# A change to a kernel

A Trainium2 kernel in raw Bass. Each change is traced through the code before it is run; then its result is given, and at the end why.

## The inputs

From the reference program:

~~~python
kernel_name = 'mk_gnn_resnorm_d2_gnn_r32_d7b6f4'
~~~

The reference program's inputs, by name, type and shape:

~~~text
x: float32 [3125, 64]
src: int32 [100000]
dst: int32 [100000]
edge_attr_16: float32 [100000, 16]
L0_gnn_W_att: float32 [64, 16]
L0_gnn_W_i: float32 [64, 64]
L0_gnn_b_i: float32 [64]
L0_gnn_W_j: float32 [64, 64]
L0_gnn_b_j: float32 [64]
L0_gnn_W_v: float32 [64, 64]
L0_gnn_b_v: float32 [64]
L0_gnn_res_dense_W: float32 [3, 64, 64]
L0_gnn_res_dense_b: float32 [3, 64]
L0_gnn_res_res_W: float32 [3, 64, 64]
L0_gnn_res_res_b: float32 [3, 64]
L0_gnn_gate: float32 [64]
L1_gnn_l1_wq: float32 [64, 128]
L1_gnn_l1_bq: float32 [128]
L1_gnn_l1_wk: float32 [64, 128]
L1_gnn_l1_bk: float32 [128]
L1_gnn_l1_wv: float32 [64, 128]
L1_gnn_l1_bv: float32 [128]
L1_gnn_l1_ws: float32 [64, 64]
L1_gnn_l1_bs: float32 [64]
L1_gnn_l2_wq: float32 [64, 128]
L1_gnn_l2_bq: float32 [128]
L1_gnn_l2_wk: float32 [64, 128]
L1_gnn_l2_bk: float32 [128]
L1_gnn_l2_wv: float32 [64, 128]
L1_gnn_l2_bv: float32 [128]
L1_gnn_l2_ws: float32 [64, 64]
L1_gnn_l2_bs: float32 [64]
~~~

## The kernel

This version passes the check below. Parts that the changes do not touch are left out, as marked.

~~~python
from contextlib import ExitStack
import concourse.bass as bass
from concourse import mybir
N = 3125
E = 100000
F = 64
R = 16
P = 125
NT = N // P
EJ = E // P
G = 8
NG = EJ // G
HALF = (NT + 1) // 2
HC = HALF * P
LC = HC // 5
BLK = 2
D = BLK * P
NC = -(-NT // BLK)
ND = NC * D
QC = ND // 10
RING = 5
BANKS = 6
LAG = 3
ACCS = G
BIG = 1e30
FLOOR = -1e20
HEADS = 2
EXP_LN_SET = 6
VW = F + 1
ATT = NC * NT
def build(nc, x, src, dst, edge_attr, W_att, W_i, b_i, W_j, b_j, W_v, b_v, rd_W, rd_b, rr_W, rr_b, gate,
# ... lines 32 to 35 left out
    ALU = mybir.AluOpType
    ACT = mybir.ActivationFunctionType
    AX = mybir.AxisListType.X
    layers = [(wq1, bq1, wk1, bk1, wv1, bv1, ws1, bs1), (wq2, bq2, wk2, bk2, wv2, bv2, ws2, bs2)]
    xj_dram = nc.dram_tensor("xj_rows", [N, F], f32, kind="Internal").ap()
    acc_dram = [nc.dram_tensor(f"message_sums{u}", [N + P, F], f32, kind="Internal").ap() for u in range(ACCS)]
    cnt_dram = nc.dram_tensor("edge_counts", [N * ND + P, 1], f32, kind="Internal").ap()
    cnt_rows = cnt_dram[0:N * ND, :].rearrange("(t p d) o -> p t (d o)", p=P, t=NT)
    log_dram = nc.dram_tensor("log_counts", [NT, P, ND], f32, kind="Internal").ap()
    ctx = ExitStack()
    with ctx:
        ctx.enter_context(nc.allow_non_contiguous_dma(reason="short bias columns"))
        def sb(name, cols, dt=f32):
            return ctx.enter_context(nc.sbuf_tensor(name, [128, cols], dt))
        sems = {}
        def sem(name):
            if name not in sems:
                sems[name] = ctx.enter_context(nc.semaphore(name))
            return sems[name]
        T = sb("scores", 2 * NT * HEADS * D)
# ... lines 56 to 66 left out
        CL = sb("counts_and_logs", 2 * RING * D)
        qct = sb("q_chunk", HEADS * D)
        WL = sb("layer_weights", 2 * (128 + 128 + 192))
        BC = sb("bias_columns", 12)
# ... lines 71 to 73 left out
        halfc = sb("half_column", 1)
        kh = sb("keys16", 2 * G, f16)
        PS = ctx.enter_context(nc.psum_tensor("PS", [128, 8, 512], f32))
        def grid(t, a, off=0, b=None, parts=128):
            return t[0:parts, off:off + a * b].rearrange("p (a b) -> p a b", b=b)
        X = Xt[0:P, :].rearrange("p (j h f) -> p j h f", h=2, f=F)
        X1 = grid(X1t, NT, 0, F, P)
        H = grid(Ht, NT, 0, F, P)
        SK = grid(SKt, NT, 0, F, P)
        BD = grid(SKt, 9, 0, 128)
        BDraw = grid(T, 9, 0, 128)
        xT2 = O1t[:, 0:HC]
        M = kTt[:, 0:HC]
        Z = qTt[:, 0:HC]
        LG = Vt[:, 0:HC]
        XA = hTt[:, 0:HC]
        XJ = T[:, 1200:1200 + HC]
# ... lines 91 to 94 left out
        def take(n):
            at[0] += n
            return at[0] - n
        o = take(EJ)
        src_i = T[0:P, o:o + EJ].bitcast(i32)
# ... lines 100 to 122 left out
        def col(n, parts=P):
            sc[0] += n
            assert sc[0] <= 160
            return small[0:parts, sc[0] - n:sc[0]]
        srcf, dstf, tS, tC, base, sumC, preS, preP = (col(G) for _ in range(8))
        dcur = [col(G).bitcast(i32) for _ in range(2)]
# ... lines 129 to 133 left out
        srch, dsth = kh[0:P, 0:G], kh[0:P, G:2 * G]
        ACC = [grid(T, NT, u * NT * F, F, P) for u in range(ACCS)]
        AGG = X
        Tt = T[0:P, :].rearrange("p (b i h d) -> p b i h d", b=2, i=NT, h=HEADS)
        RM = Rt[0:P, :].rearrange("p (h d) -> p h d", h=HEADS)
        MB = MBt[0:P, :].rearrange("p (h d) -> p h d", h=HEADS)
        Cb = [CL[0:P, r * D:(r + 1) * D] for r in range(RING)]
        Lb = [CL[0:P, (RING + r) * D:(RING + r + 1) * D] for r in range(RING)]
        hT = hTt[0:F + 1, :]
        qT, kT, qc = qTt[:, :], kTt[:, :], qct[:, :]
        V = Vt[0:P, :].rearrange("p (t h c) -> p t h c", t=NT, h=HEADS)
        AO = [hTt[0:VW, :], O1t[0:VW, :]]
        mrow = small[0:P, 160:160 + BLK * HEADS]
        NDn = T[0:P, 0:NT * HEADS * VW].rearrange("p (t h c) -> p t h c", t=NT, h=HEADS)
        rec = T[0:P, 4000:4000 + NT * HEADS].rearrange("p (t h) -> p t h", t=NT)
        att = grid(T, NT * HEADS, 5000, F, P)
        att4 = T[0:P, 5000:5000 + NT * HEADS * F].rearrange("p (t h c) -> p t h c", t=NT, h=HEADS)
        lnsum, lnvar = T[0:P, 9000:9000 + NT], T[0:P, 9100:9100 + NT]
        lnsq = grid(T, NT, 10000, F, P)
        def wq_(l):
            return WL[0:F + 1, l * 448:l * 448 + 128]
        def wk_(l):
            return WL[0:F + 1, l * 448 + 128:l * 448 + 256]
        def wv_(l):
            return WL[0:F + 1, l * 448 + 256:l * 448 + 448]
        pairs = [PS[:, 0:3, 0:500], PS[:, 3:4, 0:P]]
        block_at = [PS[:, j // 4, (j % 4) * P:(j % 4 + 1) * P] for j in range(HALF)]
        node_at = [PS[0:P, j // 4, (j % 4) * 128:(j % 4 + 1) * 128] for j in range(HALF)]
        score_ring = [PS[0:P, r, 0:HEADS * D] for r in range(BANKS)]
        lin5 = PS[:, 0:5, 0:LC]
        def five(v):
            return v.rearrange("p (a b) -> p a b", a=5)
        fe = edge_attr.rearrange("(p j) r -> p (j r)", p=P)
        block = ctx.enter_context(nc.Block())
        @block.sync
        def _(sp):
            xv = x.rearrange("(t p) f -> p t f", p=P)
            sp.dma_start(X[:, :, 0, :], xv[:, 0:HALF, :]).then_inc(sem("x_loaded"), 16)
            sp.dma_start(X[:, 0:NT - HALF, 1, :], xv[:, HALF:NT, :]).then_inc(sem("x_loaded"), 16)
            sp.wait_ge(sem("bd_zeroed"), 1)
            for h in range(2):
                q = slice(64 * h, 64 * h + 64)
                for i, w in enumerate((W_i, W_j, W_v)):
                    sp.dma_start(BDraw[q, i, q], w).then_inc(sem("weights_loaded"), 16)
                for i, w in ((3, rd_W), (6, rr_W)):
                    sp.dma_start(BDraw[q, i:i + 3, q], w.rearrange("k g f -> g k f")).then_inc(sem("weights_loaded"), 16)
                for i, b in enumerate((b_i, b_j, b_v, gate)):
                    sp.dma_start(BC[q, i:i + 1], b.rearrange("(f o) -> f o", o=1)).then_inc(sem("weights_loaded"), 16)
                for i, b in ((4, rd_b), (7, rr_b)):
                    sp.dma_start(BC[q, i:i + 3], b.rearrange("k f -> f k")).then_inc(sem("weights_loaded"), 16)
            sp.dma_start(Watt, W_att).then_inc(sem("watt_loaded"), 16)
            sp.dma_start(src_i, src.rearrange("(p j) -> p j", p=P)).then_inc(sem("edges_loaded"), 16)
            sp.dma_start(dst_i, dst.rearrange("(p j) -> p j", p=P)).then_inc(sem("edges_loaded"), 16)
            sp.wait_ge(sem("fills_set"), 2)
            for u in range(ACCS):
                sp.dma_start(acc_dram[u].rearrange("(p t) f -> p (t f)", p=P), zero_tile).then_inc(sem("sums_cleared"), 16)
            for t in range(NT):
                if t == 5:
                    sp.wait_ge(sem("xj_stored"), 16)
                    for u in range(2):
                        sp.wait_ge(sem(f"f_loaded{u}"), 16)
# ... lines 195 to 200 left out
            def load_f(g, u):
                sp.wait_ge(sem("fT_in_psum"), g - 1)
                sp.dma_start(f8[u], fe[:, bass.ds(g * (G * R), G * R)]).then_inc(sem(f"f_loaded{u}"), 16)
# ... lines 204 to 210 left out
            for l in range(2):
# ... lines 212 to 214 left out
                def settled():
                    sp.sem_inc(sem("sync_waited"), 1)
                def load(c, i):
                    n = l * ATT + c * NT + i
                    r = i % RING
                    if not (isinstance(n, int) and n < RING):
                        sp.wait_ge(sem("scored"), n - RING + 1)
                        settled()
                        if l == 0:
                            sp.wait_ge(sem(f"log_stored{r}"), 16 * (NT // RING) * c + 16 * (i // RING))
                        settled()
                    src_rows = log_dram.rearrange("t p d -> p t d") if l else cnt_rows
                    sp.dma_start(Cb[r], src_rows[:, i, bass.ds(c * D, D)]).then_inc(sem(f"count_loaded{r}"), 16)
                def store(c, i):
                    n = l * ATT + c * NT + i
                    sp.wait_ge(sem("masked"), n + 1)
                    settled()
                    sp.dma_start(log_dram[i, :, bass.ds(c * D, D)], Cb[i % RING]).then_inc(sem(f"log_stored{i % RING}"), 16)
                def chunk(c):
                    for i in range(NT + 3):
                        if i < NT:
                            load(c, i)
                        if l == 0 and i >= 3:
                            store(c, i - 3)
# ... lines 239 to 245 left out
        def _(pool):
# ... lines 247 to 260 left out
            def settled():
                pool.sem_inc(sem("pool_waited"), 1)
            def gather(g, u, s):
                pool.indirect_dma_start(gx[u][:, s * F:(s + 1) * F], None, xj_dram,
                                        bass.IndirectOffsetOnAxis(ap=dcur[u][:, s:s + 1], axis=0)
                                        ).then_inc(sem(f"gathered{u}"), 16)
            def scatter(g, u, s):
                pool.wait_ge(sem(f"sum_added{s}"), 16 * g)
                settled()
                pool.indirect_dma_start(acc_dram[s], bass.IndirectOffsetOnAxis(ap=sidx[u][:, s:s + 1], axis=0),
                                        cm[u][:, s * F:(s + 1) * F], None, compute_op=ALU.add
                                        ).then_inc(sem(f"sum_added{s}"), 16)
                pool.wait_ge(sem("count_added"), 16 * G * g + 16 * s)
                settled()
                pool.indirect_dma_start(cnt_dram, bass.IndirectOffsetOnAxis(ap=cidx[u][:, s:s + 1], axis=0),
                                        cnt[u][:, s:s + 1], None, compute_op=ALU.add
                                        ).then_inc(sem("count_added"), 16)
            def group(g, u, gathers, scatters):
                if gathers:
                    pool.wait_ge(sem("targets_staged"), g + 1)
                if scatters:
                    pool.wait_ge(sem("combined"), g - 1)
                    pool.wait_ge(sem("indexed"), g - 1)
                settled()
                for s in range(G):
                    if gathers:
                        gather(g, u, s)
                    if scatters:
                        scatter(g - 2, u, s)
# ... lines 290 to 302 left out
                def shift(c, b, i):
                    if i == 0:
                        pool.wait_ge(sem("max_spread"), l * NC + c + 1)
                    nc.gpsimd.tensor_tensor(Tt[:, b, i], Tt[:, b, i], MB, ALU.subtract).then_inc(sem("shifted"), 1)
# ... lines 307 to 313 left out
        def _(act):
            ssp_n, lin_n = [0], [0]
            def load_exp_ln():
                act.add_instruction(mybir.InstLoadActFuncSet(name=nc.get_next_instruction_name(), engine=mybir.EngineType.Activation, act_func_set_id=EXP_LN_SET, ins=[], outs=[]))
            load_exp_ln()
            def ssp(z):
                k = ssp_n[0]
                ssp_n[0] += 1
                act.wait_ge(sem("ssp_done"), k)
                nc.scalar.activation(LG, z, ACT.Abs).then_inc(sem("ssp_abs"), 1)
                act.wait_ge(sem("ssp_abs"), k + 1)
                nc.scalar.activation(LG, LG, ACT.Exp, scale=-1.0).then_inc(sem("ssp_exp"), 1)
                act.wait_ge(sem("ssp_exp"), k + 1)
                nc.scalar.activation(LG, LG, ACT.Ln, scale=0.5, bias=halfc[:, :]).then_inc(sem("ssp_ln"), 1)
            def lin_bias(b):
                lin_n[0] += 1
                act.wait_ge(sem("lin_done"), lin_n[0])
                act.wait_ge(sem("ssp_done"), ssp_n[0])
                nc.scalar.activation(five(Z), lin5, ACT.Identity, bias=BC[:, b:b + 1]).then_inc(sem("lin_used"), 1)
                act.wait_ge(sem("lin_used"), lin_n[0])
            act.wait_ge(sem("x_blocks"), 1)
            nc.scalar.activation(xT2[:, 0:1500].rearrange("p (a b) -> p a b", a=3), pairs[0], ACT.Copy).then_inc(sem("xT_copied"), 1)
            nc.scalar.activation(xT2[:, 1500:HC].rearrange("p (a b) -> p a b", a=1), pairs[1], ACT.Copy).then_inc(sem("xT_copied"), 1)
            act.wait_ge(sem("xT_copied"), 2)
            act.wait_ge(sem("half_set"), 1)
            ssp(xT2)
            act.wait_ge(sem("bd_in_psum"), 1)
            nc.scalar.activation(BD[:, 0:8, :].rearrange("p (a b) c -> p a (b c)", a=2), PS[:, 4:6, :], ACT.Copy).then_inc(sem("bd_ready"), 1)
            nc.scalar.activation(BD[:, 8, :], PS[:, 6, 0:128], ACT.Copy).then_inc(sem("bd_ready"), 1)
            act.wait_ge(sem("watt_in_psum"), 1)
            nc.scalar.activation(WattT, PS[0:R, 7, 0:F], ACT.Copy).then_inc(sem("wattT_copied"), 1)
            lin_bias(1)
            ssp(Z)
            act.wait_ge(sem("xj_in_psum"), 1)
            for h in range(2):
                nc.scalar.activation(XJn[:, HALF * h:HALF * h + 12, :].rearrange("p (a b) f -> p a b f", a=3),
                                     PS[0:P, 0:3, :].rearrange("p a (b h f) -> p a b h f", h=2, f=F)[:, :, :, h, :],
                                     ACT.Copy).then_inc(sem("xj_part"), 1)
                nc.scalar.activation(XJn[:, HALF * h + 12, :], PS[0:P, 3, F * h:F * h + F], ACT.Copy).then_inc(sem("xj_part"), 1)
            act.wait_ge(sem("xj_part"), 4)
            act.dma_start(xj_dram.rearrange("(t p) f -> p t f", p=P), XJn[:, 0:NT, :]).then_inc(sem("xj_stored"), 16)
            act.wait_ge(sem("wblk_zeroed"), 1)
            act.wait_ge(sem("wattT_copied"), 1)
            for j in range(G):
                act.dma_start(Wblk[R * j:R * j + R, F * j:F * j + F], WattT).then_inc(sem("wblk_ready"), 16)
            for u in range(2):
                act.dma_start(f8[u], fe[:, u * G * R:(u + 1) * G * R]).then_inc(sem(f"f_loaded{u}"), 16)
            lin_bias(0)
            ssp(Z)
            def edge_group(g, u, first):
                act.wait_ge(sem("fT_in_psum"), g + 1)
                act.wait_ge(sem("g_in_psum"), g)
                nc.scalar.activation(fT, PS[:, 4, 0:P], ACT.Copy).then_inc(sem("fT_copied"), 1)
                act.wait_ge(sem("comb_in_psum"), g + 1)
                if not first:
                    for s in range(ACCS):
                        act.wait_ge(sem(f"sum_added{s}"), 16 * (g - 1))
                nc.scalar.activation(cm[u], PS[0:P, 6, :], ACT.Copy).then_inc(sem("combined"), 1)
            for u in range(2):
                edge_group(u, u, True)
            with act.Fori(1, NG // 2) as k:
                for u in range(2):
                    edge_group(2 * k + u, u, False)
            for k in range(3):
                lin_bias(4 + k)
                ssp(Z)
                lin_n[0] += 1
            act.wait_ge(sem("m_updated"), 4)
            ssp(M)
            lin_bias(2)
            act.wait_ge(sem("y_in_psum"), 1)
            for h in range(2):
                nc.scalar.activation(H[:, HALF * h:HALF * h + 12, :].rearrange("p (a b) f -> p a b f", a=3),
                                     PS[0:P, 0:3, :].rearrange("p a (b h f) -> p a b h f", h=2, f=F)[:, :, :, h, :],
                                     ACT.Copy).then_inc(sem("y_nodes"), 1)
            nc.scalar.activation(H[:, 12, :], PS[0:P, 3, 0:F], ACT.Copy).then_inc(sem("y_nodes"), 1)
            def ln_act(k):
                act.wait_ge(sem("ln_centered"), k + 1)
                nc.scalar.activation(lnsq, H, ACT.Square).then_inc(sem("ln_squared"), 1)
                act.wait_ge(sem("ln_var"), k + 1)
                nc.scalar.activation(lnvar, lnvar, ACT.Sqrt).then_inc(sem("ln_std"), 1)
            ln_act(0)
            load_exp_ln()
            for l in range(2):
                act.wait_ge(sem("hT_cleared"), l + 1)
                for b in range(7):
                    n = min(4, NT - 4 * b)
                    act.wait_ge(sem("h_block"), 7 * l + b + 1)
                    nc.scalar.activation(hT[0:F, 4 * b * P:(4 * b + n) * P], PS[0:F, b, 0:n * P], ACT.Copy
                                         ).then_inc(sem("hT_copied"), 1)
                for c in range(10):
                    act.wait_ge(sem("qk_in_psum"), 20 * l + 2 * c + 1)
                    nc.scalar.activation(qT[:, c * QC:(c + 1) * QC], PS[:, 0, 0:QC], ACT.Copy, scale=0.125).then_inc(sem("qk_copied"), 1)
                    act.wait_ge(sem("qk_in_psum"), 20 * l + 2 * c + 2)
                    nc.scalar.activation(kT[:, c * QC:(c + 1) * QC], PS[:, 1, 0:QC], ACT.Copy).then_inc(sem("qk_copied"), 1)
                def logs(c, i):
                    n = c * NT + i
                    act.wait_ge(sem(f"count_loaded{i % RING}"), 16 * (NT // RING) * c + 16 * (i // RING + 1))
                    if not (isinstance(n, int) and n < RING):
                        act.wait_ge(sem("masked"), n - RING + 1)
                    nc.scalar.activation(Lb[i % RING], Cb[i % RING], ACT.Abs).then_inc(sem("magnitude"), 1)
                    act.wait_ge(sem("magnitude"), n + 1)
                    nc.scalar.activation(Lb[i % RING], Lb[i % RING], ACT.Ln, bias=halfc[0:P, :]).then_inc(sem("logged"), 1)
                def exps(c, b, i):
                    n = l * ATT + c * NT + i
                    act.wait_ge(sem("shifted"), n + 1)
                    nc.scalar.activation(Tt[:, b, i], Tt[:, b, i], ACT.Exp).then_inc(sem("weighed"), 1)
                def stage(c, b, first, last):
                    if not last:
                        if not (isinstance(c, int) and l == 0 and c == 0):
# ... lines 424 to 446 left out
                if l == 0:
                    act.sem_inc(sem("attended"), 2)
                stage(0, 0, True, False)
                with act.Fori(0, NC // 2) as k:
                    stage(2 * k + 1, 1, False, False)
                    stage(2 * k + 2, 0, False, False)
                stage(NC, 1, False, True)
                for b in range(9):
                    n = min(3, NT - 3 * b)
# ... lines 456 to 460 left out
        def _(dve):
            ssp_n, lin_n = [0], [0]
            def ssp(z, dest):
                ssp_n[0] += 1
                dve.wait_ge(sem("ssp_ln"), ssp_n[0])
                nc.vector.scalar_tensor_tensor(dest, z, 0.0, LG, ALU.max, ALU.add).then_inc(sem("ssp_done"), 1)
            chain = [0]
            def link(ins):
                chain[0] += 1
                ins.then_inc(sem("vector_chain"), 1)
                dve.wait_ge(sem("vector_chain"), chain[0])
            nc.vector.memset(qc, 0.0).then_inc(sem("qc_zeroed"), 1)
            nc.vector.memset(halfc[:, :], 0.5).then_inc(sem("half_set"), 1)
            nc.vector.memset(X[:, HALF - 1, 1, :], 0.0).then_inc(sem("pad_zeroed"), 1)
            dve.wait_ge(sem("ident_ready"), 1)
# ... lines 476 to 480 left out
            def stage_targets(g, u):
                nc.vector.tensor_copy(dcur[u], dst_i[:, bass.ds(g * G, G)]).then_inc(sem("targets_staged"), 1)
            def stage(g):
                sl = bass.ds(g * G, G)
                nc.vector.tensor_copy(srcf, src_i[:, sl]).then_inc(sem("keys_copied"), 1)
                nc.vector.tensor_copy(dstf, dst_i[:, sl]).then_inc(sem("keys_copied"), 1)
                nc.vector.tensor_scalar(srch, src_i[:, sl], float(-(N // 2)), None, ALU.add).then_inc(sem("keys_copied"), 1)
                nc.vector.tensor_scalar(dsth, dst_i[:, sl], float(-(N // 2)), None, ALU.add).then_inc(sem("keys_copied"), 1)
                dve.wait_ge(sem("keys_copied"), 4 * g + 4)
                dve.sem_inc(sem("staged"), 1)
            def compute(g, u, k, first, last):
# ... lines 492 to 501 left out
                dve.wait_ge(sem("matched"), 4 * g + 4)
                nc.vector.tensor_tensor(SelP, SelS, SelD, ALU.mult).then_inc(sem("pairs"), 1)
                lowb = low.unsqueeze(1).to_broadcast([P, G, P])
                nc.vector.tensor_tensor(tmpS, SelS, lowb, ALU.mult).then_inc(sem("before_s"), 1)
                dve.wait_ge(sem("pairs"), g + 1)
                nc.vector.tensor_tensor(tmpP, SelP, lowb, ALU.mult).then_inc(sem("before_p"), 1)
                if not first:
                    dve.wait_ge(sem("count_added"), 16 * G * (g - 1))
                    for s in range(ACCS):
                        dve.wait_ge(sem(f"sum_added{s}"), 16 * (g - 1))
                nc.vector.tensor_reduce(cnt[u], SelP, AX, ALU.add).then_inc(sem("counted"), 1)
                dve.wait_ge(sem("before_s"), g + 1)
                nc.vector.tensor_reduce(preS, tmpS, AX, ALU.add).then_inc(sem("earlier"), 1)
                dve.wait_ge(sem("before_p"), g + 1)
                nc.vector.tensor_reduce(preP, tmpP, AX, ALU.add).then_inc(sem("earlier"), 1)
                nc.vector.scalar_tensor_tensor(base, srcf, float(ND), dstf, ALU.mult, ALU.add).then_inc(sem("cells"), 1)
                nc.vector.tensor_scalar(tS, srcf, -1.0, trash[:, 0:1], ALU.mult, ALU.add).then_inc(sem("to_trash"), 1)
                dve.wait_ge(sem("cells"), g + 1)
                nc.vector.tensor_scalar(tC, base, -1.0, trash[:, 1:2], ALU.mult, ALU.add).then_inc(sem("to_trash"), 1)
                dve.wait_ge(sem("to_trash"), 2 * g + 2)
                dve.wait_ge(sem("earlier"), 2 * g + 2)
                nc.vector.scalar_tensor_tensor(tS, preS, 0.0, tS, ALU.is_gt, ALU.mult).then_inc(sem("moved"), 1)
                nc.vector.scalar_tensor_tensor(tC, preP, 0.0, tC, ALU.is_gt, ALU.mult).then_inc(sem("moved"), 1)
                dve.wait_ge(sem("moved"), 2 * g + 2)
                nc.vector.tensor_tensor(sidx[u], tS, srcf, ALU.add).then_inc(sem("index_parts"), 1)
                nc.vector.tensor_tensor(cidx[u], tC, base, ALU.add).then_inc(sem("index_parts"), 1)
                dve.wait_ge(sem("counted"), g + 1)
                dve.wait_ge(sem("index_parts"), 2 * g + 2)
                dve.sem_inc(sem("indexed"), 1)
                if not last:
                    stage(g + 1)
                dve.wait_ge(sem(f"gathered{u}"), 16 * G * (k + 1))
                dve.wait_ge(sem("g_in_psum"), g + 1)
                nc.vector.tensor_tensor(msg.rearrange("p a b -> p (a b)"), gx[u], PS[0:P, 5, :], ALU.mult).then_inc(sem("messages"), 1)
            stage_targets(0, 0)
            stage(0)
            ssp(xT2, XA)
            ssp(Z, XJ)
            ssp(Z, M)
            dve.wait_ge(sem("low_ready"), 1)
            for u in range(2):
                compute(u, u, 0, True, False)
            with dve.Fori(1, NG // 2 - 1) as k:
                for u in range(2):
                    compute(2 * k + u, u, k, False, False)
            for u in range(2):
                compute(NG - 2 + u, u, NG // 2 - 1, False, u == 1)
            nc.vector.memset(AGG[:, HALF - 1, 1, :], 0.0).then_inc(sem("pad_zeroed"), 1)
            dve.wait_ge(sem("sums_loaded0"), 16)
            for u in range(1, ACCS - 1):
                dve.wait_ge(sem(f"sums_loaded{u}"), 16)
                link(nc.vector.tensor_tensor(ACC[0], ACC[0], ACC[u], ALU.add))
            dve.wait_ge(sem(f"sums_loaded{ACCS - 1}"), 16)
            nc.vector.tensor_tensor(AGG[:, :, 0, :], ACC[0][:, 0:HALF, :], ACC[ACCS - 1][:, 0:HALF, :], ALU.add).then_inc(sem("pad_zeroed"), 1)
            nc.vector.tensor_tensor(AGG[:, 0:NT - HALF, 1, :], ACC[0][:, HALF:NT, :], ACC[ACCS - 1][:, HALF:NT, :], ALU.add).then_inc(sem("pad_zeroed"), 1)
            dve.wait_ge(sem("pad_zeroed"), 4)
            dve.sem_inc(sem("sums_ready"), 1)
            dve.wait_ge(sem("sum_blocks"), 1)
            nc.vector.tensor_tensor(M[:, 0:1500].rearrange("p (a b) -> p a b", a=3), M[:, 0:1500].rearrange("p (a b) -> p a b", a=3),
                                    pairs[0], ALU.add).then_inc(sem("m_part"), 1)
            nc.vector.tensor_tensor(M[:, 1500:HC], M[:, 1500:HC], PS[:, 3, 0:P], ALU.add).then_inc(sem("m_part"), 1)
            dve.wait_ge(sem("m_part"), 2)
            dve.sem_inc(sem("m_updated"), 1)
            lin_n[0] = 2
            for k in range(3):
                ssp(Z, XA)
                lin_n[0] += 2
                dve.wait_ge(sem("lin_done"), lin_n[0])
                nc.vector.scalar_tensor_tensor(five(M), lin5, BC[:, 7 + k:8 + k], five(M), ALU.add, ALU.add).then_inc(sem("res_added"), 1)
                dve.wait_ge(sem("res_added"), k + 1)
                dve.sem_inc(sem("lin_used"), 1)
                dve.sem_inc(sem("m_updated"), 1)
            ssp(M, XA)
            dve.wait_ge(sem("lin_used"), 9)
            link(nc.vector.scalar_tensor_tensor(Z, xT2, BC[:, 3:4], Z, ALU.mult, ALU.add))
            nc.vector.tensor_tensor(Z, Z, xT2, ALU.add).then_inc(sem("y_ready"), 1)
            def layernorm(k, dest):
                link(nc.vector.tensor_reduce(lnsum, H, AX, ALU.add))
                link(nc.vector.tensor_scalar(lnsum, lnsum, 1.0 / F, None, ALU.mult))
                nc.vector.tensor_tensor(H, H, lnsum.unsqueeze(2).to_broadcast([P, NT, F]), ALU.subtract).then_inc(sem("ln_centered"), 1)
                dve.wait_ge(sem("ln_squared"), k + 1)
                link(nc.vector.tensor_reduce(lnvar, lnsq, AX, ALU.add))
                nc.vector.tensor_scalar(lnvar, lnvar, 1.0 / F, 1e-5, ALU.mult, ALU.add).then_inc(sem("ln_var"), 1)
                dve.wait_ge(sem("ln_std"), k + 1)
                link(nc.vector.reciprocal(lnvar, lnvar))
                return nc.vector.tensor_tensor(dest, H, lnvar.unsqueeze(2).to_broadcast([P, NT, F]), ALU.mult)
            dve.wait_ge(sem("y_nodes"), 3)
            layernorm(0, X1).then_inc(sem("h_ready"), 1)
            for l in range(2):
                link(nc.vector.memset(hTt[0:F + 1, :], 0.0))
                nc.vector.memset(hTt[F:F + 1, :], 1.0).then_inc(sem("hT_cleared"), 1)
                for h in range(HEADS):
                    nc.vector.memset(V[:, :, h, F:F + 1], 1.0).then_inc(sem("ones_set"), 1)
                for b in range(13):
                    n = min(2, NT - 2 * b)
                    dve.wait_ge(sem("v_in_psum"), 13 * l + b + 1)
                    pv = PS[0:P, 2 + b % 4, 0:n * 192].rearrange("p (t c) -> p t c", t=n)
                    for h in range(HEADS):
                        nc.vector.tensor_copy(V[:, 2 * b:2 * b + n, h, 0:F], pv[:, :, F * h:F * h + F]).then_inc(sem("v_copied"), 1)
                    nc.vector.tensor_copy(SK[:, 2 * b:2 * b + n, :], pv[:, :, 128:192]).then_inc(sem("v_copied"), 1)
                def log_mask(c, i):
                    dve.wait_ge(sem("logged"), c * NT + i + 1)
                    nc.vector.scalar_tensor_tensor(Cb[i % RING], Cb[i % RING], BIG, Lb[i % RING], ALU.mult, ALU.min
                                                   ).then_inc(sem("masked"), 1)
                def score(c, b, i):
                    n = l * ATT + c * NT + i
                    if l == 0:
                        dve.wait_ge(sem("masked"), n + 1)
                    else:
                        dve.wait_ge(sem(f"count_loaded{i % RING}"), 16 * (NT // RING) * c + 16 * (l * ATT // RING + i // RING + 1))
                    dve.wait_ge(sem("scores_in_psum"), n + 1)
                    nc.vector.tensor_tensor(Tt[:, b, i], score_ring[i % BANKS].rearrange("p (h d) -> p h d", h=HEADS),
                                            Cb[i % RING].unsqueeze(1).to_broadcast([P, HEADS, D]), ALU.add).then_inc(sem("scored"), 1)
                def running(c, b, i):
                    n = l * ATT + c * NT + i
                    dve.wait_ge(sem("scored"), n + 1)
                    if i == 0:
                        nc.vector.tensor_copy(RM, Tt[:, b, 0]).then_inc(sem("max_run"), 1)
                    else:
                        dve.wait_ge(sem("max_run"), n)
                        nc.vector.tensor_tensor(RM, RM, Tt[:, b, i], ALU.max).then_inc(sem("max_run"), 1)
                def column_max(c):
                    dve.wait_ge(sem("max_moved"), l * NC + c + 1)
                    nc.vector.tensor_reduce(mrow, PS[0:P, 7, 0:HEADS * D].rearrange("p (a b) -> p a b", b=P), AX, ALU.max
                                            ).then_inc(sem("max_reduced"), 1)
                    dve.wait_ge(sem("max_reduced"), l * NC + c + 1)
                    nc.vector.tensor_scalar(mrow, mrow, FLOOR, None, ALU.max).then_inc(sem("max_ready"), 1)
                def stage_att(c, b, first):
                    for i in range(NT + 2):
                        if i < NT and l == 0:
                            log_mask(c, i)
                        if i >= 2:
                            score(c, b, i - 2)
                            if i == 2 and not first:
                                column_max(c - 1)
                            running(c, b, i - 2)
                stage_att(0, 0, True)
                with dve.Fori(0, NC // 2) as k:
                    stage_att(2 * k + 1, 1, False)
                    stage_att(2 * k + 2, 0, False)
                column_max(NC - 1)
                dve.wait_ge(sem("att_copied"), 9 * (l + 1))
                link(nc.vector.tensor_scalar(rec, NDn[:, :, :, F], 1e-16, None, ALU.add))
                link(nc.vector.reciprocal(rec, rec))
                link(nc.vector.tensor_tensor(att, NDn.rearrange("p t h c -> p (t h) c")[:, :, 0:F],
                                             rec.rearrange("p t h -> p (t h)").unsqueeze(2).to_broadcast([P, NT * HEADS, F]), ALU.mult))
                link(nc.vector.tensor_tensor(H, att4[:, :, 0, :], att4[:, :, 1, :], ALU.add))
                ins = nc.vector.scalar_tensor_tensor(H, H, 0.5, SK, ALU.mult, ALU.add)
                if l == 0:
                    link(ins)
                    dve.sem_inc(sem("h_ready"), 1)
                else:
                    link(ins)
            link(nc.vector.tensor_tensor(H, H, X1, ALU.add))
            layernorm(1, H).then_inc(sem("result_ready"), 1)
        @block.tensor
        def _(pe):
            lin_n = [0]
            def lin(w, v):
                pe.wait_ge(sem("lin_used"), lin_n[0])
                lin_n[0] += 1
                for a in range(5):
                    ins = nc.tensor.matmul(PS[:, a, 0:LC], BD[:, w, :], v[:, a * LC:(a + 1) * LC], start=True, stop=True)
                ins.then_inc(sem("lin_done"), 1)
            pe.wait_ge(sem("ident_ready"), 1)
            pe.wait_ge(sem("x_loaded"), 32)
            pe.wait_ge(sem("pad_zeroed"), 1)
            def to_features(a, name):
                for j in range(HALF):
                    ins = nc.tensor.transpose(block_at[j], a[:, j, :, :].rearrange("p h f -> p (h f)"), ident[0:P, 0:P])
                ins.then_inc(sem(name), 1)
            def to_nodes(a, name):
                for j in range(HALF):
                    ins = nc.tensor.transpose(node_at[j], a[:, j * P:(j + 1) * P], ident[:, :])
                ins.then_inc(sem(name), 1)
            to_features(X, "x_blocks")
            pe.wait_ge(sem("weights_loaded"), 16 * 22)
            for i in range(9):
                ins = nc.tensor.transpose(PS[:, 4 + i // 4, (i % 4) * 128:(i % 4 + 1) * 128], BDraw[:, i, :], ident[:, :])
            ins.then_inc(sem("bd_in_psum"), 1)
            pe.wait_ge(sem("watt_loaded"), 16)
            nc.tensor.transpose(PS[0:R, 7, 0:F], Watt, ident[0:F, 0:F]).then_inc(sem("watt_in_psum"), 1)
            pe.wait_ge(sem("bd_ready"), 2)
            pe.wait_ge(sem("ssp_done"), 1)
            lin(1, XA)
            pe.wait_ge(sem("ssp_done"), 2)
            to_nodes(XJ, "xj_in_psum")
            pe.wait_ge(sem("xj_part"), 4)
            lin(0, XA)
            pe.wait_ge(sem("lin_used"), 2)
            pe.wait_ge(sem("ident16_ready"), 1)
            pe.wait_ge(sem("wattT_copied"), 1)
            def edge_group(g, u, k):
                pe.wait_ge(sem("staged"), g + 1)
                pe.wait_ge(sem("matched"), 4 * g)
                for key, bank in ((srch, 0), (dsth, 2)):
                    for s in range(G):
                        ins = nc.tensor.matmul(PS[0:P, bank + s // 4, (s % 4) * P:(s % 4 + 1) * P],
                                               key[:, s:s + 1].to_broadcast([P, P]), identh[0:P, 0:P], start=True, stop=True)
                ins.then_inc(sem("keys_in_psum"), 1)
                pe.wait_ge(sem(f"f_loaded{u}"), 16 * (k + 1))
                pe.wait_ge(sem("fT_copied"), g)
                nc.tensor.transpose(PS[:, 4, 0:P], f8[u], ident[0:P, 0:P]).then_inc(sem("fT_in_psum"), 1)
                pe.wait_ge(sem("fT_copied"), g + 1)
                pe.wait_ge(sem("messages"), g)
                nc.tensor.matmul(PS[0:P, 5, :], fT, Wblk, start=True, stop=True).then_inc(sem("g_in_psum"), 1)
                pe.wait_ge(sem("matched"), 4 * g + 4)
                pe.wait_ge(sem("messages"), g + 1)
                pe.wait_ge(sem("combined"), g)
                for s in range(G):
                    ins = nc.tensor.matmul(PS[0:P, 6, s * F:(s + 1) * F], SelS[:, s, :], msg[:, s, :], start=True, stop=True)
                ins.then_inc(sem("comb_in_psum"), 1)
            pe.wait_ge(sem("wblk_ready"), 16 * G)
            for u in range(2):
                edge_group(u, u, 0)
            with pe.Fori(1, NG // 2) as k:
                for u in range(2):
                    edge_group(2 * k + u, u, k)
            pe.wait_ge(sem("sums_ready"), 1)
            to_features(AGG, "sum_blocks")
            for k in range(3):
                pe.wait_ge(sem("m_updated"), 1 + k)
                lin(3 + k, M)
                pe.wait_ge(sem("ssp_done"), 4 + k)
                lin(6 + k, XA)
            pe.wait_ge(sem("ssp_done"), 7)
            lin(2, XA)
            pe.wait_ge(sem("y_ready"), 1)
            to_nodes(Z, "y_in_psum")
            pe.wait_ge(sem("layer_weights"), 16 * 16)
            for l in range(2):
                Hin = X1 if l == 0 else H
                pe.wait_ge(sem("h_ready"), l + 1)
                for b in range(7):
                    n = min(4, NT - 4 * b)
                    for t in range(n):
                        ins = nc.tensor.transpose(PS[0:F, b, t * P:(t + 1) * P], Hin[:, 4 * b + t, :], ident[0:P, 0:P])
                    ins.then_inc(sem("h_block"), 1)
                pe.wait_ge(sem("hT_copied"), 7 * (l + 1))
                def qk(c, w, bank, n):
                    pe.wait_ge(sem("qk_copied"), max(n - 1, 0))
                    nc.tensor.matmul(PS[:, bank, 0:QC], w, hT[:, c * QC:(c + 1) * QC], start=True, stop=True).then_inc(sem("qk_in_psum"), 1)
                def values(b):
                    n = min(2, NT - 2 * b)
                    v = 13 * l + b
                    pe.wait_ge(sem("v_copied"), 3 * max(v - 3, 0))
                    for t in range(n):
                        ins = nc.tensor.matmul(PS[0:P, 2 + b % 4, t * 192:(t + 1) * 192], hT[:, (2 * b + t) * P:(2 * b + t + 1) * P], wv_(l), start=True, stop=True)
                    ins.then_inc(sem("v_in_psum"), 1)
                for c in range(10):
                    qk(c, wq_(l), 0, 20 * l + 2 * c)
                    qk(c, wk_(l), 1, 20 * l + 2 * c + 1)
                    values(c)
                for b in range(10, 13):
                    values(b)
                pe.wait_ge(sem("qk_copied"), 20 * (l + 1))
                pe.wait_ge(sem("v_copied"), 39 * (l + 1))
                pe.wait_ge(sem("ones_set"), 2 * (l + 1))
                def scores(c, i):
                    n = l * ATT + c * NT + i
                    if not (isinstance(n, int) and n < BANKS):
                        pe.wait_ge(sem("scored"), n if i == 0 else n - BANKS + 1)
                    nc.tensor.matmul(score_ring[i % BANKS], kT[:, i * P:(i + 1) * P], qc, start=True, stop=True
                                     ).then_inc(sem("scores_in_psum"), 1)
                def weighted(c, b, i):
                    n = l * ATT + c * NT + i
                    pe.wait_ge(sem("weighed"), n + 1)
                    if i == 0:
                        pe.wait_ge(sem("attended"), 2 * (l * NC + c + 1))
                    for h in range(HEADS):
                        ins = nc.tensor.matmul(PS[0:VW, 6, h * D:(h + 1) * D], V[:, i, h, :], Tt[:, b, i, h, :],
                                               start=i == 0 and h == 0, stop=i == NT - 1, skip_group_check=True)
                    ins.then_inc(sem("weighted_sums"), 1)
                def move_max(c):
                    pe.wait_ge(sem("max_run"), l * ATT + (c + 1) * NT)
                    for q in range(BLK * HEADS):
                        ins = nc.tensor.transpose(PS[0:P, 7, q * P:(q + 1) * P], Rt[0:P, q * P:(q + 1) * P], ident[0:P, 0:P])
                    ins.then_inc(sem("max_moved"), 1)
                def spread_max(c):
                    pe.wait_ge(sem("max_ready"), l * NC + c + 1)
                    for q in range(BLK * HEADS):
                        ins = nc.tensor.matmul(PS[0:P, 7, q * P:(q + 1) * P], mrow[:, q:q + 1].to_broadcast([P, P]),
                                               ident[0:P, 0:P], start=True, stop=True)
                    ins.then_inc(sem("max_in_psum"), 1)
                def stage_att(c, b, first, last):
# ... lines 787 to 815 left out
_INS = ['x', 'src', 'dst', 'edge_attr_16', 'L0_gnn_W_att', 'L0_gnn_W_i', 'L0_gnn_b_i', 'L0_gnn_W_j', 'L0_gnn_b_j', 'L0_gnn_W_v', 'L0_gnn_b_v', 'L0_gnn_res_dense_W', 'L0_gnn_res_dense_b', 'L0_gnn_res_res_W', 'L0_gnn_res_res_b', 'L0_gnn_gate', 'L1_gnn_l1_wq', 'L1_gnn_l1_bq', 'L1_gnn_l1_wk', 'L1_gnn_l1_bk', 'L1_gnn_l1_wv', 'L1_gnn_l1_bv', 'L1_gnn_l1_ws', 'L1_gnn_l1_bs', 'L1_gnn_l2_wq', 'L1_gnn_l2_bq', 'L1_gnn_l2_wk', 'L1_gnn_l2_bk', 'L1_gnn_l2_wv', 'L1_gnn_l2_bv', 'L1_gnn_l2_ws', 'L1_gnn_l2_bs']
_OUTS = [((3125, 64), 'float32')]
def kernel(**inputs):
# ... lines 819 to 824 left out
    for name in _INS:
        a = _np.ascontiguousarray(inputs[name])
        arrays[f"in_{name}_dram"] = a
        args.append(nc.dram_tensor(f"in_{name}_dram", a.shape, _mybir.dt.from_np(a.dtype), kind="ExternalInput").ap())
    for i, (shape, dtype) in enumerate(_OUTS):
        dt = _mybir.dt.from_np(_np.dtype(dtype))
        args.append(nc.dram_tensor(f"out_{i}_dram", shape, dt, kind="ExternalOutput").ap())
# ... lines 832 to 835 left out
~~~

## The check

Each version is built for the chip and then run in the instruction-level simulator with its race detector on. The run must end, and the outputs must be finite and agree with the reference within bounds. A version can fail by a data race, a semaphore race, a deadlock, NaN or inf, wrong values, a read of memory that it has not written, or a refusal by the build. The simulator fills memory that was never written with NaN and refuses most reads of bytes that still belong to an earlier tile.

## Change 1, to the kernel above

~~~diff
--- before.py
+++ after.py
@@ -161,6 +161,10 @@
         node_at = [PS[0:P, j // 4, (j % 4) * 128:(j % 4 + 1) * 128] for j in range(HALF)]
         score_ring = [PS[0:P, r, 0:HEADS * D] for r in range(BANKS)]
         lin5 = PS[:, 0:5, 0:LC]
+        def product(stage, a):
+            return PS[:, (5 * stage + a) % 8, 0:LC]
+        def cols(v, a):
+            return v[:, a * LC:(a + 1) * LC]
         def five(v):
             return v.rearrange("p (a b) -> p a b", a=5)
         fe = edge_attr.rearrange("(p j) r -> p (j r)", p=P)
@@ -374,13 +378,19 @@
             with act.Fori(1, NG // 2) as k:
                 for u in range(2):
                     edge_group(2 * k + u, u, False)
-            for k in range(3):
-                lin_bias(4 + k)
-                ssp(Z)
-                lin_n[0] += 1
-            act.wait_ge(sem("m_updated"), 4)
-            ssp(M)
-            lin_bias(2)
+            for k in range(4):
+                for a in range(5):
+                    n = 5 * k + a
+                    if k < 3:
+                        act.wait_ge(sem("block_biased"), n + 1)
+                        nc.scalar.activation(cols(LG, a), cols(Z, a), ACT.Abs).then_inc(sem("block_abs"), 1)
+                    else:
+                        act.wait_ge(sem("residual_added"), 10 + a + 1)
+                        nc.scalar.activation(cols(LG, a), cols(M, a), ACT.Abs).then_inc(sem("block_abs"), 1)
+                    act.wait_ge(sem("block_abs"), n + 1)
+                    nc.scalar.activation(cols(LG, a), cols(LG, a), ACT.Exp, scale=-1.0).then_inc(sem("block_exp"), 1)
+                    act.wait_ge(sem("block_exp"), n + 1)
+                    nc.scalar.activation(cols(LG, a), cols(LG, a), ACT.Ln, scale=0.5, bias=halfc[:, :]).then_inc(sem("block_ln"), 1)
             act.wait_ge(sem("y_in_psum"), 1)
             for h in range(2):
                 nc.scalar.activation(H[:, HALF * h:HALF * h + 12, :].rearrange("p (a b) f -> p a b f", a=3),
@@ -562,19 +572,29 @@
             nc.vector.tensor_tensor(M[:, 1500:HC], M[:, 1500:HC], PS[:, 3, 0:P], ALU.add).then_inc(sem("m_part"), 1)
             dve.wait_ge(sem("m_part"), 2)
             dve.sem_inc(sem("m_updated"), 1)
-            lin_n[0] = 2
             for k in range(3):
-                ssp(Z, XA)
-                lin_n[0] += 2
-                dve.wait_ge(sem("lin_done"), lin_n[0])
-                nc.vector.scalar_tensor_tensor(five(M), lin5, BC[:, 7 + k:8 + k], five(M), ALU.add, ALU.add).then_inc(sem("res_added"), 1)
-                dve.wait_ge(sem("res_added"), k + 1)
-                dve.sem_inc(sem("lin_used"), 1)
-                dve.sem_inc(sem("m_updated"), 1)
-            ssp(M, XA)
-            dve.wait_ge(sem("lin_used"), 9)
-            link(nc.vector.scalar_tensor_tensor(Z, xT2, BC[:, 3:4], Z, ALU.mult, ALU.add))
-            nc.vector.tensor_tensor(Z, Z, xT2, ALU.add).then_inc(sem("y_ready"), 1)
+                for a in range(5):
+                    dve.wait_ge(sem("product_done"), 10 * k + a + 1)
+                    nc.vector.tensor_scalar(cols(Z, a), product(2 * k, a), BC[:, 4 + k:5 + k], None, ALU.add
+                                            ).then_inc(sem("block_biased"), 1)
+                for a in range(5):
+                    dve.wait_ge(sem("block_ln"), 5 * k + a + 1)
+                    nc.vector.scalar_tensor_tensor(cols(XA, a), cols(Z, a), 0.0, cols(LG, a), ALU.max, ALU.add).then_inc(sem("block_ssp"), 1)
+                for a in range(5):
+                    dve.wait_ge(sem("product_done"), 10 * k + 5 + a + 1)
+                    nc.vector.scalar_tensor_tensor(cols(M, a), product(2 * k + 1, a), BC[:, 7 + k:8 + k], cols(M, a), ALU.add, ALU.add
+                                                   ).then_inc(sem("residual_added"), 1)
+            for a in range(5):
+                dve.wait_ge(sem("block_ln"), 15 + a + 1)
+                nc.vector.scalar_tensor_tensor(cols(XA, a), cols(M, a), 0.0, cols(LG, a), ALU.max, ALU.add).then_inc(sem("block_ssp"), 1)
+            for a in range(5):
+                dve.wait_ge(sem("product_done"), 30 + a + 1)
+                nc.vector.scalar_tensor_tensor(cols(Z, a), cols(xT2, a), BC[:, 3:4], product(6, a), ALU.mult, ALU.add
+                                               ).then_inc(sem("gated"), 1)
+            for a in range(5):
+                dve.wait_ge(sem("gated"), a + 1)
+                nc.vector.scalar_tensor_tensor(cols(Z, a), cols(Z, a), BC[:, 2:3], cols(xT2, a), ALU.add, ALU.add
+                                               ).then_inc(sem("y_ready"), 1)
             def layernorm(k, dest):
                 link(nc.vector.tensor_reduce(lnsum, H, AX, ALU.add))
                 link(nc.vector.tensor_scalar(lnsum, lnsum, 1.0 / F, None, ALU.mult))
@@ -719,14 +739,19 @@
                     edge_group(2 * k + u, u, k)
             pe.wait_ge(sem("sums_ready"), 1)
             to_features(AGG, "sum_blocks")
+            pe.wait_ge(sem("m_updated"), 1)
             for k in range(3):
-                pe.wait_ge(sem("m_updated"), 1 + k)
-                lin(3 + k, M)
-                pe.wait_ge(sem("ssp_done"), 4 + k)
-                lin(6 + k, XA)
-            pe.wait_ge(sem("ssp_done"), 7)
-            lin(2, XA)
-            pe.wait_ge(sem("y_ready"), 1)
+                for a in range(5):
+                    if k:
+                        pe.wait_ge(sem("residual_added"), 5 * (k - 1) + a + 1)
+                    nc.tensor.matmul(product(2 * k, a), BD[:, 3 + k, :], cols(M, a), start=True, stop=True).then_inc(sem("product_done"), 1)
+                for a in range(5):
+                    pe.wait_ge(sem("block_ssp"), 5 * k + a + 1)
+                    nc.tensor.matmul(product(2 * k + 1, a), BD[:, 6 + k, :], cols(XA, a), start=True, stop=True).then_inc(sem("product_done"), 1)
+            for a in range(5):
+                pe.wait_ge(sem("block_ssp"), 15 + a + 1)
+                nc.tensor.matmul(product(6, a), BD[:, 2, :], cols(XA, a), start=True, stop=True).then_inc(sem("product_done"), 1)
+            pe.wait_ge(sem("y_ready"), 5)
             to_nodes(Z, "y_in_psum")
             pe.wait_ge(sem("layer_weights"), 16 * 16)
             for l in range(2):
~~~

### Trace

1. Inventory of the diff.
- Helpers: `product(stage, a)` is PS bank `(5*stage+a)%8`, columns 0:LC; `cols` is a slice of LC columns.
- ACT: three `lin_bias`/`ssp` rounds, the `m_updated` 4 wait, `ssp(M)` and `lin_bias(2)` go. In their place come twenty block triples Abs/Exp/Ln on LG, with `block_biased`, `residual_added`, `block_abs`, `block_exp`, `block_ln`.
- DVE: block bias into Z, block ssp into XA, block residual into M, then `gated` and `y_ready` on Z.
- PE: 35 single matmuls with `product_done`; `to_nodes` waits for `y_ready` 5.

2. Shapes. N=3125, P=125, NT=25, HALF=13, HC=1625, LC=325. Five slices cover 1625 exactly. 325 fp32 are 1300 bytes, inside a 2 KiB bank. Banks per stage: 0: 0-4; 1: 5,6,7,0,1; 2: 2-6; 3: 7,0,1,2,3; 4: 4,5,6,7,0; 5: 1-5; 6: 6,7,0,1,2.

3. Entry to the phase on PE. Are banks 0-4 free at stage 0? Banks 0-3 hold the blocks of `to_features(AGG, ...)`, read by the two `m_part` adds; DVE waits `m_part` 2, then `sem_inc(sem("m_updated"), 1)`, and PE waits for 1. Bank 4 held fT, whose copy PE awaited with `fT_copied` g+1.

4. Banks 5, 6, 7 were not written here before. Bank 5's last reader is the message multiply; PE waited `messages` g+1 in the last group. Bank 7 held Watt, read by ACT; PE waited `wattT_copied`. Bank 6's last reader is ACT's `combined` copy, and PE waited only for `combined` g, one short. What covers the last copy? Stage 1 a=1 (bank 6) waits `block_ssp` 2, from DVE after `block_ln` 2, from ACT instructions issued after that copy on a strictly FIFO queue. The scatters also wait on `combined` (up to g-1 for group g-2's rows) before the sums that DVE loads; the SP lines between are left out. The ACT chain alone closes it.

5. Bank reuse, stage by stage.
- Stage 1 a=3, bank 0: waits `block_ssp` 4. That needs `block_ln` 4, for which ACT waited `block_biased` 4, so the read of product(0,0) is over. a=4, bank 1: same with 5.
- Stage 2: banks 2-4 were read by biases 3-5, complete through `block_ssp` 5. Bank 5 (a=3) waits `residual_added` 4, its reader was 1; bank 6 waits 5, its reader was 2.
- Stage 3: banks 7,0,1 were read by residuals 3,4,5, awaited in stage 2 (up to 5). Banks 2,3 were read by biases 6,7; `block_ssp` 9 and 10 imply them.
- Stage 4: banks 4,5,6 were read by biases 8,9,10, implied by `block_ssp` 10. Bank 7 (reader residual 6) waits 9; bank 0 (reader 7) waits 10.
- Stage 5: banks 1,2,3 were read by residuals 8,9,10, awaited. Banks 4,5 were read by biases 11,12, implied by `block_ssp` 14 and 15.
- Stage 6: banks 6,7,0 were read by biases 13-15, done. Banks 1,2 (readers residuals 11,12) wait `block_ssp` 19 and 20, whose Abs waited `residual_added` 14 and 15.
Every reader is finished before the writer of the same bank starts, so no collision follows.

6. `to_nodes(Z)` writes banks 0-3. Banks 0-2 were read by `gated` 3-5, each awaited by DVE before its `y_ready`. Bank 3 was read by residual 13, earlier in the chain. PE waits all five.

7. Counts. `product_done`: stage 2k gives 10k+1..10k+5, stage 2k+1 gives 10k+6..10k+10, stage 6 gives 31..35. DVE waits `10*k+a+1`, `10*k+5+a+1` and `30+a+1`: matching. `block_ln` reaches 20; last wait is 20. `residual_added` reaches 15; ACT waits 11..15 and PE at k=2 waits 6..10. Each new semaphore has one incrementing engine.

8. Deadlock? PE stage 0 needs only `m_updated`; DVE biases five; ACT makes `block_ln` 1-5; DVE makes `block_ssp` 1-5; PE runs stage 1; DVE residuals 1-5; stage 2 follows. At k=3, ACT needs `residual_added` 11, which DVE issues before its wait for `block_ln` 16. No engine waits for something queued behind its own wait.

9. LG. The removed `ssp` waited for `ssp_done`. Can the first new Abs overwrite LG before DVE's `ssp(Z, M)` has read it? ACT waits `block_biased` 1, from a DVE instruction queued after that read, with the whole edge phase and waits on later DVE results between. FIFO completion closes it. In k=1, Abs slice a waits `block_biased` 6+a, behind `product_done` 11+a; PE had already awaited `block_ssp` 5. In k=3, `residual_added` 11+a stands behind stage 5's matmul a, which waited `block_ssp` 11+a, exactly the reader of that LG slice.

10. Z and XA. Bias k=1 overwrites Z slice a; ACT's Abs and DVE's ssp of k=0 precede `block_ssp` 5 and hence `product_done` 11. DVE's ssp reads Z after `block_ln`, which stands behind `block_biased`, so the same-engine read-after-write has its semaphore. XA at k=0: the old reader is `lin(0, XA)`, whose `lin_done` ACT awaited. At k=1 DVE had passed `product_done` 15; at k=3, 30.

11. M. Residual writes follow `product_done` 10k+6, past stage 2k's reads. The k=0 slice straddling column 1500 is safe since both `m_part` were awaited. Residual k=1 reads M written at k=0; stage 2 waited `residual_added`. The final ssp reads M behind ACT's wait on the same counter.

12. Values. BC 4-6 are the rd biases, 7-9 the rr biases, 2 is b_v, 3 the gate. Weights 3+k, 6+k and 2 match the old calls. The end is gate·xT2 + product + b_v + xT2, the old sum in another order; Z at `gated` is a pure output. BC reaches DVE through PE's `weights_loaded` wait.

13. Legality: each DVE instruction has one PSUM input, fp32, starting at partition 0; outputs are in SBUF. The matmul operands are as in `lin`. Seven net new semaphores keep clear of the 256 on the core, of which some are reserved, by the visible names, though the total is not printed in full.

14. Removed increments: `lin_used` and `lin_done` stop early, `m_updated` ends at 1, `ssp_done` at 3. No printed wait asks for more; PE's `lin_used` 2 is met by the two early `lin_bias` calls. The left-out SP and Pool lines cannot be checked.

15. Weighing. No fault was found. The riskiest new access is PE's write to bank 6 in stage 1 after ACT's last `combined` read, closed by `pe.wait_ge(sem("block_ssp"), 5 * k + a + 1)` through `block_ln`. The likely outcome is a pass.

Verdict before the run: it passes the check (chance of passing: 89 in 100).

### Result

The version passed the check.

## Why change 1 passed

A near version failed with a data race:

~~~text
PsumBankConflict: PSUM bank conflict (core 0): Activation READ(PS) and the earlier DVE READ(PS) both use PSUM bank 0, partitions 0-31, and nothing orders them: the earlier instruction is DVE instruction #2320 and engine Activation is only synchronized with DVE instructions through #2319.
[cut]
~~~

From that version to this one:

~~~diff
--- before.py
+++ after.py
@@ -383,6 +383,6 @@
                     n = 5 * k + a
                     if k < 3:
-                        act.wait_ge(sem("product_done"), 10 * k + a + 1)
-                        nc.scalar.activation(cols(LG, a), product(2 * k, a), ACT.Abs, bias=BC[:, 4 + k:5 + k]).then_inc(sem("block_abs"), 1)
+                        act.wait_ge(sem("block_biased"), n + 1)
+                        nc.scalar.activation(cols(LG, a), cols(Z, a), ACT.Abs).then_inc(sem("block_abs"), 1)
                     else:
                         act.wait_ge(sem("residual_added"), 10 + a + 1)
@@ -576,10 +576,9 @@
                 for a in range(5):
                     dve.wait_ge(sem("product_done"), 10 * k + a + 1)
-                    nc.vector.tensor_scalar(cols(Z, a), product(2 * k, a), BC[:, 4 + k:5 + k], 0.0, ALU.add, ALU.max
-                                            ).then_inc(sem("block_max"), 1)
+                    nc.vector.tensor_scalar(cols(Z, a), product(2 * k, a), BC[:, 4 + k:5 + k], None, ALU.add
+                                            ).then_inc(sem("block_biased"), 1)
                 for a in range(5):
                     dve.wait_ge(sem("block_ln"), 5 * k + a + 1)
-                    dve.wait_ge(sem("block_max"), 5 * k + a + 1)
-                    nc.vector.tensor_tensor(cols(XA, a), cols(Z, a), cols(LG, a), ALU.add).then_inc(sem("block_ssp"), 1)
+                    nc.vector.scalar_tensor_tensor(cols(XA, a), cols(Z, a), 0.0, cols(LG, a), ALU.max, ALU.add).then_inc(sem("block_ssp"), 1)
                 for a in range(5):
                     dve.wait_ge(sem("product_done"), 10 * k + 5 + a + 1)
~~~

The place where this could most easily have broken is the read of each stage `2k` product out of PSUM.

In the near version ACT read it (`product(2 * k, a)` with `bias=BC[:, 4 + k:5 + k]`) and DVE read the same slice for `block_max`. Both waited only for `product_done` at `10 * k + a + 1`. That orders each engine after the matmul, but not against the other. Its message says so: an Activation read and DVE read #2320 both use bank 0, partitions 0-31, with ACT synchronized only through #2319. The pair is likely the two reads of `product(0, 0)`, which lies in bank 0; the message names no tile.

The passing version leaves DVE as the only reader of the block products. DVE adds the bias into `cols(Z, a)` and increments `block_biased`. ACT takes `cols(Z, a)` from SBUF after `act.wait_ge(sem("block_biased"), n + 1)`. That wait also puts ACT behind the DVE read of PSUM.

The deciding rule is that two engines may not access one bank and quadrant unordered, reads against reads included. It comes from the message, and the Trainium skill's PSUM page states the same, measured on trn2. That the near version would fail on a chip is not run.

The trace in hindsight. The forecast was right. Step 5 decided most of it: recounted, its banks, its waits (residuals 4, 5, 9, 10; ssp 4, 5, 9, 10, 14, 15, 19, 20) and the read behind each hold. Step 10 names the chain from `block_biased` through `block_ln`.

No step that the verdict rests on is false. Step 13 is loose: the `block_ssp` and `y_ready` instructions on DVE have no PSUM input, so each DVE instruction has at most one. One gap: the steps weigh PE writes against readers and never ask whether ACT and DVE both read a product bank, the risk the near version hit. Step 1 does not name what ACT's Abs reads, which is `cols(Z, a)`, or `cols(M, a)` at k=3, both in SBUF.

The pass is consistent with step 4's closure of bank 6 and step 8's order. Steps 4 and 14 mention left-out SP and Pool lines; the pass shows no race or hang came from them in the simulator.

To carry over. When a change makes two engines consume one matmul product, check that their PSUM reads of the same bank and quadrant are ordered with each other, not only after the matmul; one engine copying to SBUF with a completion increment that the other awaits does this.
